# A change to a kernel

A Trainium2 kernel in Tile. Each change is traced through the code before it is run; then its result is given, and at the end why.

## The inputs

From the reference program:

~~~python
kernel_name = 'mk_macaron_d1_jaxref_r4_edfe48'
_drawn_inputs = setup_inputs
def setup_inputs(seed: int=0):
    np.random.seed(seed)
    _w = jnp.asarray
    def _L0_attn_setup():
        import jax, jax.numpy as jnp
        import numpy as np
        B, T, D = (2, 512, 256)
        H = 16
        HD = D // H
        WINDOW = 128
        N_GLOBAL = 1
        SCALE = 1.0 / np.sqrt(HD)
        def _attend_mask(T):
            idx = jnp.arange(T)
            dist = jnp.abs(idx[:, None] - idx[None, :])
            attend = dist <= WINDOW
            glb = idx < N_GLOBAL
            attend = attend | glb[:, None] | glb[None, :]
            return attend
        key = jax.random.key(seed)
        ks = jax.random.split(key, 5)
        scale_w = 1.0 / np.sqrt(D)
        return {'x': jax.random.normal(ks[0], (B, T, D), dtype=jnp.float32), 'Wq': jax.random.normal(ks[1], (D, D), dtype=jnp.float32) * scale_w, 'Wk': jax.random.normal(ks[2], (D, D), dtype=jnp.float32) * scale_w, 'Wv': jax.random.normal(ks[3], (D, D), dtype=jnp.float32) * scale_w, 'Wo': jax.random.normal(ks[4], (D, D), dtype=jnp.float32) * scale_w}
    _L0_attn_in = _L0_attn_setup()
    def _L0_ffn_setup():
        import jax, jax.numpy as jnp
        import numpy as np
        CAPACITY_FACTOR = 1.25
        key = jax.random.key(seed)
        ks = jax.random.split(key, 6)
        B, S, H, E = (4, 1024, 256, 8)
        scale = 1.0 / np.sqrt(H)
        return {'tokens': jax.random.normal(ks[0], (B, S, H), dtype=jnp.float32), 'gate_w': jax.random.normal(ks[1], (E, H), dtype=jnp.float32) * scale, 'w1': jax.random.normal(ks[2], (E, H, H), dtype=jnp.float32) * scale, 'b1': jax.random.normal(ks[3], (E, H), dtype=jnp.float32) * 0.01, 'w2': jax.random.normal(ks[4], (E, H, H), dtype=jnp.float32) * scale, 'b2': jax.random.normal(ks[5], (E, H), dtype=jnp.float32) * 0.01}
    _L0_ffn_in = _L0_ffn_setup()
    _d = {'L0_attn_x': _L0_attn_in['x'], 'L0_attn_Wq': _L0_attn_in['Wq'], 'L0_attn_Wk': _L0_attn_in['Wk'], 'L0_attn_Wv': _L0_attn_in['Wv'], 'L0_attn_Wo': _L0_attn_in['Wo'], 'L0_ffn_gate_w': _L0_ffn_in['gate_w'], 'L0_ffn_w1': _L0_ffn_in['w1'], 'L0_ffn_b1': _L0_ffn_in['b1'], 'L0_ffn_w2': _L0_ffn_in['w2'], 'L0_ffn_b2': _L0_ffn_in['b2']}
    _x0 = _d['L0_attn_x']
    _d['L0_attn_x'] = jax.random.normal(jax.random.fold_in(jax.random.key(seed), 1), (4, 2048, 256), dtype=_x0.dtype)
    del _x0
    return _d
def setup_inputs(seed=0):
    import zlib
    import numpy as np
    out = dict(_drawn_inputs(seed))
    spreads = {}
    factors = {}
    for name, (base, spread) in spreads.items():
        noise = np.random.default_rng([zlib.crc32(name.encode()), seed]).standard_normal(out[name].shape)
        drawn = base * np.exp(spread * noise) if base else spread * noise
        out[name] = jnp.asarray(drawn.astype(out[name].dtype))
    for name, factor in factors.items():
        out[name] = (out[name] * factor).astype(out[name].dtype)
    return out
~~~

## The kernel

This version passes the check below. Parts that the changes do not touch are left out, as marked.

~~~python
from contextlib import ExitStack
import numpy as np
import concourse.bass as bass
import concourse.tile as tile
from concourse import mybir
from concourse.bass import ds
from concourse._compat import with_exitstack
F32 = mybir.dt.float32
F32R = mybir.dt.float32r
I32 = mybir.dt.int32
AF = mybir.ActivationFunctionType
ALU = mybir.AluOpType
AX = mybir.AxisListType
ET = mybir.EngineType
PSUM = bass.MemoryType.PSUM
P = 128
D = 256
H = 16
HD = 16
E = 8
WIN = 128
EPS = 1e-5
SCALE = 0.25
NEG = -1.0e30
ALL = (ET.PE, ET.DVE, ET.Activation, ET.Pool, ET.SP)
C_ID = 0
# ... lines 27 to 32 left out
def constants():
# ... lines 34 to 37 left out
    for h in range(2):
        for j in range(H):
            c[:, C_BD + h * H + j] = (j == 8 * h + p // HD)
    c[:, C_REV:C_REV + E] = E - np.arange(E)
    c[:, C_HM:C_HM + H] = (p[:, None] % H == np.arange(H)[None])
# ... lines 43 to 48 left out
def macaron(ctx: ExitStack, tc: tile.TileContext, x, wq, wk, wqT, wkT, wvT, woT,
            gT, w1T, b1, w2T, b2, cst, out):
    nc = tc.nc
    N = x.shape[0]
    T = 2048
    B = N // T
    NT = N // P
    NCH = N // 512
    CAP = int(1.25 * N / E)
    qD = tc.dram_tile([B * 2 * D, T], F32, name="qD")
    kD = tc.dram_tile([B * 2 * D, T], F32, name="kD")
    qp = tc.dram_tile([B * D, T], F32, name="qp")
# ... lines 61 to 67 stand in the diff
    cs = keep.tile([P, C_N], F32, name="cs")
    nc.sync.dma_start(cs, cst)
    ident = cs[:, C_ID:C_ID + P]
    ones = cs[:, C_ONE:C_ONE + P]
    bdm = cs[:, C_BD:C_BD + 32].rearrange("p (h j) -> p h j", h=2)
# ... lines 73 to 84 stand in the diff
        nc.vector.tensor_tensor(out=l_, in0=src, in1=h_, op=ALU.subtract)
    def kview(w):
        return w.rearrange("(k p) n -> p k n", p=P)
    def layernorm(pool, xt, nt, parts=P, tag=""):
        st = pool.tile([parts, nt, 6], F32, name="st" + tag)
        mv = pool.tile([parts, nt, 2], F32, name="mv" + tag)
        for t in range(nt):
            nc.vector.bn_stats(out=st[:, t, :], in_=xt[:, t, :])
        for t in range(nt):
            nc.vector.bn_aggr(out=mv[:, t, :], in_=st[:, t, :])
        ve = pool.tile([parts, nt], F32, name="ve" + tag)
        r = pool.tile([parts, nt], F32, name="r" + tag)
        tm = pool.tile([parts, nt], F32, name="tm" + tag)
        nc.vector.tensor_scalar(out=ve, in0=mv[:, :, 1], scalar1=EPS, scalar2=None, op0=ALU.add)
        nc.scalar.activation(tm, ve, AF.Ln)
        nc.scalar.activation(r, tm, AF.Exp, scale=-0.5)
        nc.vector.tensor_tensor(out=tm, in0=r, in1=r, op=ALU.mult)
# ... lines 102 to 108 stand in the diff
        return xh
    def mm3(out_, lh, ll, rh, rl, start, stop):
        nc.tensor.matmul(out_, lh, rh, start=start, stop=False)
        nc.tensor.matmul(out_, lh, rl, start=False, stop=False)
        nc.tensor.matmul(out_, ll, rh, start=False, stop=stop)
    class Proj:
        def __init__(self, stack, redo):
            self.redo = redo
            sfx = "r" if redo else ""
            self.w = w = stack.enter_context(tc.tile_pool(name="pw" + sfx, bufs=1))
            self.s = stack.enter_context(tc.tile_pool(name="ps" + sfx, bufs=2))
            self.pp = stack.enter_context(tc.tile_pool(name="pp" + sfx, bufs=1, space=PSUM))
            self.pv = stack.enter_context(tc.tile_pool(name="pv" + sfx, bufs=2, space=PSUM))
            self.pq = stack.enter_context(tc.tile_pool(name="pq" + sfx, bufs=3 if redo else 4, space=PSUM))
            nb = 1 if redo else B
# ... lines 124 to 127 left out
            self.wf = wf = w.tile([P, 2, 776], F32, name="wf")
            wn = w.tile([P, 2, 512], F32, name="wn")
            x0 = w.tile([B, 1, D], F32, name="x0")
            src = x1 if redo else x
            nc.sync.dma_start(x0[:, 0, :], src.rearrange("(b t) d -> b t d", b=B)[:, 0, :])
# ... lines 133 to 142 left out
            pt = self.pq.tile([P, 512], F32, name="qk")
# ... lines 144 to 147 left out
            pr = self.pq.tile([P, 512], F32, name="qk")
# ... lines 149 to 159 left out
            ah = w.tile([P, B, 2, 32], F32R, name="ah")
            al = w.tile([P, B, 2, 32], F32R, name="al")
# ... lines 162 to 175 left out
            else:
                for b in range(B):
                    nc.sync.dma_start(aD[b * P:(b + 1) * P, 0:64], f32(ah[:, b]).rearrange("p k n -> p (k n)"))
                    nc.sync.dma_start(aD[b * P:(b + 1) * P, 64:128], f32(al[:, b]).rearrange("p k n -> p (k n)"))
# ... lines 180 to 183 left out
        def chunk(self, b, cc):
            redo = self.redo
            s = self.s
            tok = ds(b * T + cc * 512, 512)
            crow = ds(b * (4 * P) + cc * P, P)
            cols = ds(cc * 512, 512)
            vb = 0 if redo else b
            xt = s.tile([P, 4, D], F32, name="xt")
            src = x1 if redo else x
            nc.sync.dma_start(xt, src[tok, :].rearrange("(t p) d -> p t d", p=P))
            if not redo:
                nc.gpsimd.dma_start(x1[tok, :].rearrange("(t p) d -> p t d", p=P), xt)
            xh = layernorm(s, xt, 4)
            px = self.pp.tile([P, 2, 512], F32, name="px")
            for t in range(4):
                for k in range(2):
                    nc.tensor.transpose(px[:, k, t * P:(t + 1) * P], xh[:, t, k * P:(k + 1) * P], ident)
            xT_h = s.tile([P, 2, 512], F32R, name="xT_h")
            xT_l = s.tile([P, 2, 512], F32R, name="xT_l")
# ... lines 203 to 211 stand in the diff
                    tk = slice(t * P, (t + 1) * P)
# ... lines 213 to 219 stand in the diff
            for m in range(4):
                pq = self.pq.tile([P, 512], F32, name="qk")
                for k in range(2):
                    mk = slice(m * P, (m + 1) * P)
                    mm3(pq, self.qk_h[:, k, mk], self.qk_l[:, k, mk], xT_h[:, k, :], xT_l[:, k, :],
                        k == 0, k == 1)
                th = s.tile([P, 512], F32R, name="th", bufs=3)
                tl = s.tile([P, 512], F32R, name="tl", bufs=3)
                split(th, tl, pq)
                dst = (qD if m < 2 else kD).rearrange("(b h l d) t -> b l h d t", h=H, l=2, d=HD)
                hs = slice(8 * (m % 2), 8 * (m % 2) + 8)
                for l, tt in enumerate((th, tl)):
                    nc.sync.dma_start(dst[ds(b, 1), l, hs, :, cols], f32(tt))
                if m < 2:
                    tp = s.tile([P, 16, 32], F32, name="tp")
                    nc.gpsimd.tensor_copy(tp, f32(th).rearrange("p (g i) -> p i g", i=16))
                    nc.sync.dma_start(qp[ds(b * D + m * P, P), cols], tp.rearrange("p i g -> p (i g)"))
    def route(pool, psum, lg, name):
        bc = lambda a: a.unsqueeze(2).to_broadcast([P, NT, E])
        bce = lambda a: a.unsqueeze(1).to_broadcast([P, NT, E])
        red = pool.tile([P, NT], F32, name="red")
        pr = pool.tile([P, NT, E], F32, name="pr")
        wt = pool.tile([P, NT, E], F32, name="wt")
        t0 = pool.tile([P, NT, E], F32, name="t0")
        o1 = pool.tile([P, NT, E], F32, name="o1")
        TT = nc.vector.tensor_tensor
        TR = nc.vector.tensor_reduce
        TR(out=red, in_=lg, op=ALU.max, axis=AX.X)
        TT(out=pr, in0=lg, in1=bc(red), op=ALU.subtract)
        nc.scalar.activation(pr, pr, AF.Exp)
        TR(out=red, in_=pr, op=ALU.add, axis=AX.X)
        nc.vector.reciprocal(red, red)
        TT(out=pr, in0=pr, in1=bc(red), op=ALU.mult)
        for k in range(2):
            src = pr if k == 0 else wt
            TR(out=red, in_=src, op=ALU.max, axis=AX.X)
            TT(out=t0, in0=src, in1=bc(red), op=ALU.is_ge)
            TT(out=t0, in0=t0, in1=bce(rev), op=ALU.mult)
            TR(out=red, in_=t0, op=ALU.max, axis=AX.X)
            TT(out=t0 if k else o1, in0=t0, in1=bc(red), op=ALU.is_equal)
            if k == 0:
                nc.vector.scalar_tensor_tensor(out=wt, in0=o1, scalar=-4.0, in1=pr, op0=ALU.mult, op1=ALU.add)
        TT(out=o1, in0=o1, in1=t0, op=ALU.add)
        TT(out=wt, in0=pr, in1=o1, op=ALU.mult)
        cnt = pool.tile([P, E], F32, name="cnt")
        TR(out=cnt, in_=o1.rearrange("p t e -> p e t"), op=ALU.add, axis=AX.X)
        pc = psum.tile([P, E], F32, name="pc")
        nc.tensor.matmul(pc, ones, cnt, start=True, stop=True)
        kp = pool.tile([P, E], F32, name="kp")
        nc.vector.tensor_scalar(out=kp, in0=pc, scalar1=float(CAP), scalar2=None, op0=ALU.is_le)
        fl = pool.tile([1, 1], I32, name="fl")
        TR(out=fl, in_=kp[0:1, :], op=ALU.max, axis=AX.X)
        v = nc.values_load(fl[0:1, 0:1], engines=ALL, min_val=0, max_val=1,
                           skip_runtime_bounds_check_because="a comparison's result, 0 or 1")
        return v, wt, kp
    def ffn(wt, kp, src, dst):
        with ExitStack() as st:
            w = st.enter_context(tc.tile_pool(name="fw", bufs=1))
            s = st.enter_context(tc.tile_pool(name="fs", bufs=1))
            ps = st.enter_context(tc.tile_pool(name="fp", bufs=2, space=PSUM))
# ... lines 280 to 292 left out
            with tc.For_i(0, NT, 1) as i:
# ... lines 294 to 297 left out
                xh = layernorm(s, acc, 1, tag="f")
                px = ps.tile([P, 2, P], F32, name="fx")
                for k in range(2):
                    nc.tensor.transpose(px[:, k, :], xh[:, 0, k * P:(k + 1) * P], ident)
                xT = s.tile([P, 2, P], F32, name="fxT")
                nc.vector.tensor_copy(xT, px)
                for e in range(E):
# ... lines 305 to 310 left out
                                             start=(k == 0), stop=(k == 1))
                        nc.scalar.activation(z[:, f, :], ph[:, f, :], AF.Identity, bias=b1s[:, e, f:f + 1])
                    nc.scalar.activation(ez, z, AF.Exp, scale=-1.0)
                    nc.vector.tensor_scalar(out=ez, in0=ez, scalar1=1.0, scalar2=None, op0=ALU.add)
                    nc.vector.reciprocal(ez, ez)
                    nc.vector.tensor_tensor(out=z, in0=z, in1=ez, op=ALU.mult)
                    py = ps.tile([P, D], F32, name="fy")
                    for k in range(2):
                        nc.tensor.matmul(py, z[:, k, :], w2s[:, e, k, :], start=(k == 0), stop=False)
                    nc.tensor.matmul(py, ones[0:1, :], b2s[:, e, :], start=False, stop=True)
# ... lines 321 to 326 stand in the diff
            pj.chunk(c // 4, c % 4)
# ... lines 328 to 338 stand in the diff
                pj = Proj(st2, True)
                with tc.For_i(0, B, 1) as ib:
                    pj.batch(ib)
                    with tc.For_i(0, 4, 1) as ic:
# ... lines 343 to 369 stand in the diff
        mx_tiles = {}
        ef = {}
        def load_khm(hh, qc):
            b, hf = divmod(hh, 2)
            lo, hi = max(0, 512 * qc - P), min(T, 512 * qc + 640)
            t_ = b2_.tile([P, 768], F32R, name="khm")
            src = kD.rearrange("(b h l d) t -> b l h d t", h=H, l=2, d=HD)[b, 0, 8 * hf:8 * hf + 8, :, lo:hi]
            nc.sync.dma_start(f32(t_[:, lo - (512 * qc - P):hi - (512 * qc - P)]), src)
            kh_tiles[hh, qc] = t_
        def load_bd(hh, sc):
            b, hf = divmod(hh, 2)
            t_ = bd_t[sc % 3]
            src = qp[b * D + hf * P:b * D + (hf + 1) * P, :].rearrange("r (c i g) -> r c i g", c=4, g=32)
            g0 = 16 * (sc % 2)
            for j in range(8):
                r = slice(j * HD, (j + 1) * HD)
                nc.sync.dma_start(f32(t_[r, r, :]), src[r, sc // 2, :, g0:g0 + 16])
        def max_group(hh, g):
            if g == 0:
                load_khm(hh, 0)
                load_bd(hh, 0)
                load_bd(hh, 1)
            if g % 16 == 0 and g // 16 + 2 < 8:
                load_bd(hh, g // 16 + 2)
            if g % 32 == 8 and g < 96:
# ... lines 395 to 440 stand in the diff
            vb = b2_.tile([P, D], F32, name="v0b")
            nc.gpsimd.dma_start(vb, vD[b * 4 * P:b * 4 * P + 1, 0:D].to_broadcast([P, D]))
            v0[b] = vb
            TR = nc.vector.tensor_reduce
            TT = nc.vector.tensor_tensor
            m1 = b2_.tile([P, H], F32, name="m1")
            TR(out=m1, in_=sq[:, b].rearrange("p t h -> p h t"), op=ALU.max, axis=AX.X)
            px = p_x.tile([P, 512], F32, name="px")
            nc.tensor.transpose(px[0:H, 0:P], m1, ident)
            m2 = b2_.tile([H, 1], F32, name="m2")
            TR(out=m2, in_=px[0:H, 0:P], op=ALU.max, axis=AX.X)
            dg = b2_.tile([H, H], F32, name="dg")
            nc.vector.tensor_scalar(out=dg, in0=ident[0:H, 0:H], scalar1=m2, scalar2=None, op0=ALU.mult)
            px = p_x.tile([P, 512], F32, name="px")
            nc.tensor.matmul(px[:, 0:H], ones[0:H, :], dg, start=True, stop=True)
            p0 = b2_.tile([P, 16, H], F32, name="p0", bufs=1)
            TT(out=p0, in0=sq[:, b], in1=px[:, 0:H].unsqueeze(1).to_broadcast([P, 16, H]), op=ALU.subtract)
            nc.scalar.activation(p0, p0, AF.Exp, scale=SCALE)
            TR(out=m1, in_=p0.rearrange("p t h -> p h t"), op=ALU.add, axis=AX.X)
            px = p_x.tile([P, 512], F32, name="px")
# ... lines 461 to 483 stand in the diff
            b, u = divmod(U, 4)
            kt = kp_t[sq_]
            cols = slice(1024 * sq_, 1024 * sq_ + 1024)
            for pr in range(2):
                for s in range(2):
                    r = (b * H + 4 * u + 2 * pr + s) * 32
                    q = 64 * s
                    nc.sync.dma_start(f32(kt[q:q + 32, pr, :]), kD[r:r + 32, cols])
                    nc.sync.dma_start(f32(kt[q + 32:q + 48, pr, :]), kD[r:r + 16, cols])
# ... lines 493 to 499 stand in the diff
                    q = 64 * s
                    nc.sync.dma_start(f32(qt[q:q + 16, pr, :]), qD[r:r + 16, :])
                    nc.sync.dma_start(f32(qt[q + 16:q + 48, pr, :]), qD[r:r + 32, :])
            units[U] = qt
        def load_v(b, c):
            nc.gpsimd.dma_start(vt_t[c][:, :, 0:HD, :].rearrange("p t d h -> p t (d h)"),
                                vD[(4 * b + c) * P:(4 * b + c + 1) * P, :].rearrange("p (t n) -> p t n", t=4))
        def load_m(U):
            b, u = divmod(U, 4)
            qt = f32(units[U])
            for pr in range(2):
                r = b * H + 4 * u + 2 * pr
                nc.sync.dma_start(bass.AP(qt.tensor, qt.offset + 48 * 2 * T + pr * T, [[64 * 2 * T, 2], [1, T]]),
                                  mD[r:r + 2, :])
        pt_tiles = {}
        pv_tiles = {}
        aq = {}
        def scores(U, kb, heads):
            kt = kp_of[U, kb // 8]
            qt = units[U]
            k0 = P * (kb % 8)
            q0 = max(0, P * (kb - 1))
            q1 = min(T, P * (kb + 2))
# ... lines 523 to 536 stand in the diff
            if kb > 0:
                nc.gpsimd.affine_select(out=pt[:, :, 0:P], in_=pt[:, :, 0:P], pattern=[[0, 4], [1, P]],
                                        compare_op=ALU.is_ge, fill=0.0, base=0, channel_multiplier=-1)
            if kb < 15:
                nc.gpsimd.affine_select(out=pt[:, :, 2 * P:3 * P], in_=pt[:, :, 2 * P:3 * P],
                                        pattern=[[0, 4], [-1, P]],
                                        compare_op=ALU.is_ge, fill=0.0, base=0, channel_multiplier=1)
        def values(U, kb):
            pt = pt_tiles.pop(kb)
            vt = vt_t[kb // 4]
            u = U % 4
            q0 = max(0, P * (kb - 1))
            q1 = min(T, P * (kb + 2))
            while q0 < q1:
                qb = q0 // 512
                e = min(q1, 512 * (qb + 1))
                first = kb == max(0, 4 * qb - 1)
                last = kb == min(15, 4 * qb + 4)
                if first:
                    pvt = p_v.tile([P, 512], F32, name="pv")
                    pv_tiles[qb] = pvt
                pv = pv_tiles[qb]
                c0 = q0 - P * (kb - 1)
                for h in range(4):
                    nc.tensor.matmul(pv[32 * h:32 * h + 32, q0 - 512 * qb:e - 512 * qb],
                                     vt[:, kb % 4, :, 4 * u + h], pt[:, h, c0:c0 + e - q0],
                                     start=first, stop=last, skip_group_check=True,
                                     tile_position=(0, 32 * h))
                if last:
                    norm(U, qb)
                q0 = e
# ... lines 568 to 574 stand in the diff
                aq[b, qb] = at
            at = aq[b, qb]
            def body():
                px = p_x.tile([P, 512], F32, name="px")
                for t in range(4):
                    nc.tensor.transpose(px[:, t * P:(t + 1) * P], ps_[:, t * P:(t + 1) * P], ident)
                pxv = px.rearrange("p (t h e) -> p t h e", t=4, h=4)
                e_ = ef[b, qb]
                sl = slice(4 * u, 4 * u + 4)
                TT = nc.vector.tensor_tensor
                lt = b2_.tile([P, 4, 4], F32, name="lt")
                TT(out=lt, in0=pxv[:, :, :, 16], in1=e_[:, :, 0, sl], op=ALU.mult)
                TT(out=lt, in0=lt, in1=e_[:, :, 1, sl], op=ALU.add)
                nc.vector.reciprocal(lt, lt)
                TT(out=e_[:, :, :, sl], in0=e_[:, :, :, sl], in1=lt.unsqueeze(2).to_broadcast([P, 4, 2, 4]),
                   op=ALU.mult)
                bc = lambda a: a.unsqueeze(3).to_broadcast([P, 4, 4, HD])
                TT(out=at[:, :, sl, :], in0=pxv[:, :, :, 0:HD], in1=bc(e_[:, :, 0, sl]), op=ALU.mult)
                tmp = b2_.tile([P, 4, 4, HD], F32, name="tmp")
                vb = v0[b].rearrange("p (e h) -> p h e", e=HD)[:, sl, :]
                nc.gpsimd.tensor_tensor(out=tmp, in0=vb.unsqueeze(1).to_broadcast([P, 4, 4, HD]),
                                        in1=bc(e_[:, :, 1, sl]), op=ALU.mult)
# ... lines 597 to 604 stand in the diff
            def s1():
                at = aq[b, qb].rearrange("p t h e -> p t (h e)")
                if qb == 0 and tp == 0:
                    nc.vector.tensor_copy(aq[b, qb][0:1, 0], o0[b].rearrange("p (e h) -> p h e", e=HD))
                px = p_x.tile([P, 512], F32, name="px")
                pxv = px.rearrange("p (t k n) -> p t k n", t=2, k=2)
                for t in range(2):
                    for k in range(2):
                        nc.tensor.transpose(pxv[:, t, k, :], at[:, 2 * tp + t, k * P:(k + 1) * P], ident)
                ah = b2_.tile([P, 2, 2, P], F32R, name="ah")
                al = b2_.tile([P, 2, 2, P], F32R, name="al")
                split(ah, al, pxv)
                xr = b2_.tile([P, 2, D], F32, name="xr", bufs=1)
                nc.sync.dma_start(xr, x1[tok:tok + 256, :].rearrange("(t p) d -> p t d", p=P))
                stt.update(ah=ah, al=al, xr=xr)
            def s2():
                px = p_x.tile([P, 512], F32, name="px")
                for t in range(2):
# ... lines 623 to 629 stand in the diff
            def s3():
                px = p_x.tile([P, 512], F32, name="px")
                pxv = px.rearrange("p (t k n) -> p t k n", t=2, k=2)
                for t in range(2):
                    for k in range(2):
# ... lines 635 to 651 stand in the diff
        load_q(0)
        for g in range(NG):
            max_group(0, g)
# ... lines 655 to 682 stand in the diff
                    load_q(U + 1)
                    load_k(U + 1, 0)
                if kb == 15 and U + 1 < NU:
                    load_m(U + 1)
# ... lines 687 to 699 stand in the diff
        v, wt, kp = route(rp, rps, LG2, "2")
        with tc.If(v > 0):
            ffn(wt, kp, out, out)
_INS = ['x', 'wq', 'wk', 'wqT', 'wkT', 'wvT', 'woT', 'gT', 'w1T', 'b1', 'w2T', 'b2', 'cst']
def layouts(i):
    a = {k: np.asarray(v) for k, v in i.items()}
    x = a['L0_attn_x']
    d = {
        'x': x.reshape(-1, x.shape[-1]),
        'wq': a['L0_attn_Wq'], 'wk': a['L0_attn_Wk'],
        'wqT': a['L0_attn_Wq'].T, 'wkT': a['L0_attn_Wk'].T,
        'wvT': a['L0_attn_Wv'].T, 'woT': a['L0_attn_Wo'].T,
        'gT': a['L0_ffn_gate_w'].T,
        'w1T': a['L0_ffn_w1'].transpose(0, 2, 1),
        'w2T': a['L0_ffn_w2'].transpose(0, 2, 1),
        'b1': a['L0_ffn_b1'].reshape(E, 2, P).transpose(2, 0, 1),
# ... lines 716 to 719 left out
def kernel(**inputs):
# ... lines 721 to 726 left out
    for name in _INS:
        a = arrays_in[name]
        arrays[f"in_{name}_dram"] = a
        args.append(nc.dram_tensor(f"in_{name}_dram", a.shape, mybir.dt.from_np(a.dtype), kind="ExternalInput").ap())
    args.append(nc.dram_tensor("out_0_dram", (shape[0] * shape[1], shape[2]), F32, kind="ExternalOutput").ap())
# ... lines 732 to 735 left out
~~~

## The check

Each version is built for the chip and then run in the instruction-level simulator with its race detector on. The run must end, and the outputs must be finite and agree with the reference within bounds. A version can fail by a data race, a semaphore race, a deadlock, NaN or inf, wrong values, a read of memory that it has not written, or a refusal by the build. The simulator fills memory that was never written with NaN and refuses most reads of bytes that still belong to an earlier tile. Tile gives a tile its slot at its first write; tiles of one tag take their slots in the order in which the code first writes them, while other ready work may be reordered; a deadlock over slots is found when the kernel is built. The race detector takes semaphore waits and drains, with what follows from them, as order. Queue order serves between TensorE's matmuls and transposes, except in the row-tile case below; on another engine it does not order a compute instruction's write after an earlier compute instruction's read, whatever the distance. It also counts as data races, when nothing orders them, two engines on one PSUM bank and 32-partition quadrant, reads included; two matmuls from different row tiles of one tiling mode into one bank and quadrant; and two Pool instructions in which different Q7 cores both read or both write the same 16 partitions, the cores being counted from each operand's start partition. A wait on an engine's compute instruction covers its earlier compute instructions. Most reads of SBUF or PSUM bytes last written under another tensor's name are refused, padding included.

## Change 1, to the kernel above

~~~diff
--- before.py
+++ after.py
@@ -61,7 +61,7 @@
     vD = tc.dram_tile([NCH * P, 4 * D], F32, name="vD")
     x1 = tc.dram_tile([N, D], F32, name="x1")
     mD = tc.dram_tile([B * H, T], F32, name="mD")
-    gD = tc.dram_tile([NCH * P, 160], F32, name="gD")
+    gD = tc.dram_tile([NCH * P, 128], F32, name="gD")
     aD = tc.dram_tile([B * P, 128], F32, name="aD")
     wD = tc.dram_tile([NT * P, E], F32, name="wD")
     keep = ctx.enter_context(tc.tile_pool(name="keep", bufs=1))
@@ -73,12 +73,12 @@
     rev = cs[:, C_REV:C_REV + E]
     band = cs[:, C_BAND:C_BAND + 272]
     hm = cs[:, C_HM:C_HM + H]
-    gsm = keep.tile([P, NT, 40], F32, name="gsm")
+    gsm = keep.tile([P, NT, 32], F32, name="gsm")
     LG2 = keep.tile([P, NT, E], F32, name="LG2")
     wo_h = keep.tile([P, 2, D], F32R, name="wo_h")
     wo_l = keep.tile([P, 2, D], F32R, name="wo_l")
-    gw_h = keep.tile([P, 2, E], F32R, name="gw_h")
-    gw_l = keep.tile([P, 2, E], F32R, name="gw_l")
+    gw2 = keep.tile([P, 2, 2 * E], F32R, name="gw2")
+    gwz = keep.tile([P, 2, 2 * E], F32R, name="gwz")
     f32 = lambda a: a.bitcast(F32)
     def split(h_, l_, src):
         nc.scalar.copy(h_, src)
@@ -102,7 +102,7 @@
         nc.vector.tensor_tensor(out=tm, in0=tm, in1=ve, op=ALU.mult)
         nc.vector.tensor_scalar(out=tm, in0=tm, scalar1=-0.5, scalar2=1.5, op0=ALU.mult, op1=ALU.add)
         nc.vector.tensor_tensor(out=r, in0=r, in1=tm, op=ALU.mult)
-        xh = pool.tile([parts, nt, D], F32, name="xh" + tag)
+        xh = pool.tile([parts, nt, D], F32, name="xh" + tag, bufs=1 if tag else None)
         for t in range(nt):
             nc.vector.tensor_scalar(out=xh[:, t, :], in0=xt[:, t, :], scalar1=mv[:, t, 0:1],
                                     scalar2=r[:, t:t + 1], op0=ALU.subtract, op1=ALU.mult)
@@ -203,9 +203,10 @@
             split(xT_h, xT_l, px)
             vst = s.tile([P, 4, HD, H], F32, name="vst")
             if redo:
-                gs = s.tile([P, 4, 40], F32, name="gs")
+                gs = s.tile([P, 4, 32], F32, name="gs")
             else:
                 gs = gsm[:, 4 * (4 * b + cc):4 * (4 * b + cc) + 4, :]
+                lg = lg1[:, 4 * (4 * b + cc):4 * (4 * b + cc) + 4, :]
             for t in range(4):
                 pv = self.pv.tile([P, 512], F32, name="pv")
                 for k in range(2):
@@ -213,7 +214,11 @@
                     mm3(pv[:, 0:296], xT_h[:, k, tk], xT_l[:, k, tk], self.vm_h[:, vb, k, :],
                         self.vm_l[:, vb, k, :], k == 0, k == 1)
                 nc.scalar.copy(vst[:, t].rearrange("p d h -> p h d"), pv[:, 0:256].rearrange("p (h d) -> p h d", d=HD))
-                nc.vector.tensor_copy(gs[:, t, :], pv[:, 256:296])
+                if redo:
+                    nc.vector.tensor_copy(gs[:, t, :], pv[:, 264:296])
+                else:
+                    nc.vector.tensor_copy(lg[:, t, :], pv[:, 256:264])
+                    nc.vector.tensor_copy(gs[:, t, :], pv[:, 264:296])
             nc.sync.dma_start(vD[crow, :], vst.rearrange("p t d h -> p (t d h)"))
             if redo:
                 nc.sync.dma_start(gD[crow, :], gs.rearrange("p t n -> p (t n)"))
@@ -321,6 +326,10 @@
                     nc.vector.scalar_tensor_tensor(out=acc[:, 0, :], in0=py, scalar=wti[:, e:e + 1],
                                                    in1=acc[:, 0, :], op0=ALU.mult, op1=ALU.add)
                 nc.sync.dma_start(dst[ds(i * P, P), :], acc[:, 0, :])
+    TABLES = "natural_log_exp_and_others"
+    nc.scalar.preload_act_table_set(TABLES)
+    lgp = ExitStack()
+    lg1 = lgp.enter_context(tc.tile_pool(name="lgp", bufs=1)).tile([P, NT, E], F32, name="lg1")
     with ExitStack() as st:
         pj = Proj(st, False)
         for c in range(NCH):
@@ -328,11 +337,13 @@
         wof = pj.w.tile([P, 2, D], F32, name="wof")
         nc.sync.dma_start(wof, kview(woT))
         split(wo_h, wo_l, wof)
-        split(gw_h, gw_l, pj.wf[:, :, 768:776])
+        nc.vector.memset(f32(gwz), 0.0)
+        split(gw2[:, :, 0:E], gw2[:, :, E:2 * E], pj.wf[:, :, 768:776])
+        nc.scalar.copy(gwz[:, :, 0:E], pj.wf[:, :, 768:776])
     with ExitStack() as st:
         rp = st.enter_context(tc.tile_pool(name="rp", bufs=1))
         rps = st.enter_context(tc.tile_pool(name="rps", bufs=1, space=PSUM))
-        v, wt, kp = route(rp, rps, gsm[:, :, 0:E], "1")
+        v, wt, kp = route(rp, rps, lg1, "1")
         with tc.If(v > 0):
             ffn(wt, kp, x1, x1)
             with ExitStack() as st2:
@@ -343,27 +354,31 @@
                         pj.chunk(ib, ic)
             nc.sync.dma_start(gsm.rearrange("p (c t) n -> p c (t n)", t=4),
                               gD.rearrange("(c p) n -> p c n", p=P))
+    lgp.close()
+    nc.scalar.preload_act_table_set(TABLES)
     with ExitStack() as st:
         bp = st.enter_context(tc.tile_pool(name="bp", bufs=1))
         b2_ = st.enter_context(tc.tile_pool(name="b2_", bufs=2))
         b3_ = st.enter_context(tc.tile_pool(name="b3_", bufs=3))
         p_s = st.enter_context(tc.tile_pool(name="p_s", bufs=3, space=PSUM))
         p_v = st.enter_context(tc.tile_pool(name="p_v", bufs=2, space=PSUM))
-        p_m = st.enter_context(tc.tile_pool(name="p_m", bufs=2, space=PSUM))
-        p_x = st.enter_context(tc.tile_pool(name="p_x", bufs=1, space=PSUM))
+        p_x = st.enter_context(tc.tile_pool(name="p_x", bufs=3, space=PSUM))
         NH = 2 * B
         NG = T // 16
         kp_t = [bp.tile([P, 2, 1024], F32R, name=f"kp{i}") for i in range(2)]
+        qt_t = [bp.tile([P, 2, T], F32R, name=f"qt{i}") for i in range(2)]
         bd_t = [bp.tile([P, P, 16], F32R, name=f"bd{i}") for i in range(3)]
         vt_t = [bp.tile([P, 4, 32, H], F32, name=f"vt{i}") for i in range(4)]
         for t_ in kp_t:
             nc.vector.memset(f32(t_), 1.0)
+        for t_ in qt_t:
+            nc.vector.memset(f32(t_), 0.0)
         for t_ in bd_t:
             nc.gpsimd.memset(f32(t_), 0.0)
         for t_ in vt_t:
             nc.vector.memset(t_[:, :, HD:2 * HD, :], 1.0)
-        s0 = gsm[:, :, 24:40].rearrange("p (b t) h -> p b t h", b=B)
-        sq = gsm[:, :, 8:24].rearrange("p (b t) h -> p b t h", b=B)
+        s0 = gsm[:, :, 16:32].rearrange("p (b t) h -> p b t h", b=B)
+        sq = gsm[:, :, 0:16].rearrange("p (b t) h -> p b t h", b=B)
         nc.vector.memset(s0[:, :, 0, :], NEG)
         nc.vector.memset(s0[0:1, :, 1, :], NEG)
         kh_tiles = {}
@@ -395,46 +410,77 @@
                 load_khm(hh, g // 32 + 1)
             if g % 32 == 0:
                 mxt = b2_.tile([P, 32], F32, name="mx")
-                mx_tiles[hh] = mxt
+                mx_tiles[hh, g // 32] = mxt
             lo = max(0, 16 * g - WIN)
             hi = min(T, 16 * g + 16 + WIN)
             off = lo - (16 * g - WIN)
             n = hi - lo
             k0 = lo - (512 * (g // 32) - P)
-            pm = p_m.tile([P, 512], F32, name="pm")
+            pm = p_x.tile([P, 512], F32, name="px")
             nc.tensor.matmul(pm[:, 0:n], bd_t[g // 16 % 3][:, :, g % 16], kh_tiles[hh, g // 32][:, k0:k0 + n],
                              start=True, stop=True)
             jk = b2_.tile([P, 272], F32, name="jk")
             nc.vector.tensor_tensor_reduce(out=jk[:, 0:n], in0=pm[:, 0:n], in1=band[:, off:off + n], scale=1.0,
                                            scalar=NEG, op0=ALU.add, op1=ALU.max,
-                                           accum_out=mx_tiles[hh][:, g % 32:g % 32 + 1])
+                                           accum_out=mx_tiles[hh, g // 32][:, g % 32:g % 32 + 1])
             if g % 32 == 31:
-                max_finish(hh, g // 32)
+                qc = g // 32
+                def fin1():
+                    max_finish2(hh, qc, max_finish(hh, qc))
+                if hh == 0:
+                    fin1()
+                else:
+                    add_chain([fin1])
         def max_finish(hh, qc):
             b, hf = divmod(hh, 2)
             px = p_x.tile([P, 512], F32, name="px")
-            nc.tensor.transpose(px[0:32, 0:P], mx_tiles[hh], ident)
+            nc.tensor.transpose(px[0:32, 0:P], mx_tiles[hh, qc], ident)
             ng = b2_.tile([32, P], F32R, name="ng")
             nc.scalar.mul(ng, px[0:32, 0:P], -1.0)
             rows = mD[b * H + hf * 8:b * H + hf * 8 + 8, qc * 512:(qc + 1) * 512]
             nc.sync.dma_start(rows.rearrange("h (g i) -> g h i", i=16), f32(ng).rearrange("g (h i) -> g h i", i=16))
+            return rows
+        def max_finish2(hh, qc, rows):
+            b, hf = divmod(hh, 2)
             mr = b2_.tile([8, 512], F32, name="mr", bufs=1)
             nc.sync.dma_start(mr, rows)
-            py = p_x.tile([P, 512], F32, name="px")
-            for t in range(4):
-                nc.tensor.transpose(py[:, t * 8:(t + 1) * 8], mr[:, t * P:(t + 1) * P], ident[0:8, 0:8])
-            if hf == 0:
-                e_ = b2_.tile([P, 4, 2, H], F32, name="ef", bufs=10)
-                ef[b, qc] = e_
-            nm = py[:, 0:32].rearrange("p (t h) -> p t h", t=4)
-            sl = slice(hf * 8, hf * 8 + 8)
-            a = s0[:, b, 4 * qc:4 * qc + 4, sl]
-            e_ = ef[b, qc]
-            mt = b2_.tile([P, 4, 8], F32, name="mt")
-            nc.vector.scalar_tensor_tensor(out=mt, in0=a, scalar=-1.0, in1=nm, op0=ALU.mult, op1=ALU.min)
-            nc.vector.tensor_tensor(out=e_[:, :, 0, sl], in0=mt, in1=nm, op=ALU.subtract)
-            nc.vector.tensor_tensor(out=e_[:, :, 1, sl], in0=mt, in1=a, op=ALU.add)
-            nc.scalar.activation(e_[:, :, :, sl], e_[:, :, :, sl], AF.Exp, scale=SCALE)
+            def f():
+                py = p_x.tile([P, 512], F32, name="px")
+                for t in range(4):
+                    nc.tensor.transpose(py[:, t * 8:(t + 1) * 8], mr[:, t * P:(t + 1) * P], ident[0:8, 0:8])
+                if hf == 0:
+                    e_ = b2_.tile([P, 4, 2, H], F32, name="ef", bufs=10)
+                    ef[b, qc] = e_
+                nm = py[:, 0:32].rearrange("p (t h) -> p t h", t=4)
+                sl = slice(hf * 8, hf * 8 + 8)
+                a = s0[:, b, 4 * qc:4 * qc + 4, sl]
+                e_ = ef[b, qc]
+                mt = b2_.tile([P, 4, 8], F32, name="mt")
+                nc.vector.scalar_tensor_tensor(out=mt, in0=a, scalar=-1.0, in1=nm, op0=ALU.mult, op1=ALU.min)
+                nc.vector.tensor_tensor(out=e_[:, :, 0, sl], in0=mt, in1=nm, op=ALU.subtract)
+                nc.vector.tensor_tensor(out=e_[:, :, 1, sl], in0=mt, in1=a, op=ALU.add)
+                nc.scalar.activation(e_[:, :, :, sl], e_[:, :, :, sl], AF.Exp, scale=SCALE)
+            if hh == 0:
+                f()
+            else:
+                add_chain([f], wait=3)
+        chains = []
+        now = [0]
+        def add_chain(stages, wait=1, gap=2, lane=None):
+            chains.append([now[0] + wait, list(stages), gap, lane])
+        def run_chain():
+            lanes = set()
+            for ch in chains:
+                if ch[3] in lanes:
+                    continue
+                if ch[3] is not None:
+                    lanes.add(ch[3])
+                if ch[0] <= now[0]:
+                    ch[1].pop(0)()
+                    ch[0] = now[0] + ch[2]
+                    if not ch[1]:
+                        chains.remove(ch)
+                    return
         o0 = {}
         v0 = {}
         def token0(b):
@@ -461,23 +507,34 @@
             nc.tensor.matmul(px[:, 32:32 + H], ones, m1, start=True, stop=True)
             rl = b2_.tile([P, H], F32, name="rl")
             nc.vector.reciprocal(rl, px[:, 32:32 + H])
-            px = p_x.tile([P, 512], F32, name="px")
-            for k in range(2):
-                for t in range(16):
-                    nc.tensor.matmul(px[:, k * H:(k + 1) * H], vt_t[t // 4][:, t % 4, 8 * k:8 * k + 8, :].rearrange("p d h -> p (d h)"), p0[:, t, :],
-                                     start=(t == 0), stop=(t == 15))
-            ot = b2_.tile([P, 2, H], F32, name="ot")
-            TT(out=ot, in0=px[:, 0:32].rearrange("p (k h) -> p k h", k=2),
-               in1=rl.unsqueeze(1).to_broadcast([P, 2, H]), op=ALU.mult)
-            TT(out=ot, in0=ot, in1=hm.unsqueeze(1).to_broadcast([P, 2, H]), op=ALU.mult)
-            oc = b2_.tile([P, 2], F32, name="oc")
-            TR(out=oc, in_=ot, op=ALU.add, axis=AX.X)
-            px = p_x.tile([P, 512], F32, name="px")
-            for k in range(2):
-                nc.tensor.transpose(px[0:1, k * P:(k + 1) * P], oc[:, k:k + 1], ident)
-            orow = b2_.tile([1, D], F32, name="orow")
-            nc.vector.tensor_copy(orow, px[0:1, 0:D])
-            o0[b] = orow
+            hold = {}
+            def part(i):
+                def f():
+                    if i == 0:
+                        px = p_x.tile([P, 512], F32, name="px")
+                        hold[0] = px
+                    px = hold[0]
+                    for t in range(4 * (i % 4), 4 * (i % 4) + 4):
+                        k = i // 4
+                        nc.tensor.matmul(px[:, k * H:(k + 1) * H],
+                                         vt_t[t // 4][:, t % 4, 8 * k:8 * k + 8, :].rearrange("p d h -> p (d h)"),
+                                         p0[:, t, :], start=(t == 0), stop=(t == 15))
+                return f
+            def fin():
+                px = hold[0]
+                ot = b2_.tile([P, 2, H], F32, name="ot")
+                TT(out=ot, in0=px[:, 0:32].rearrange("p (k h) -> p k h", k=2),
+                   in1=rl.unsqueeze(1).to_broadcast([P, 2, H]), op=ALU.mult)
+                TT(out=ot, in0=ot, in1=hm.unsqueeze(1).to_broadcast([P, 2, H]), op=ALU.mult)
+                oc = b2_.tile([P, 2], F32, name="oc")
+                TR(out=oc, in_=ot, op=ALU.add, axis=AX.X)
+                px = p_x.tile([P, 512], F32, name="px")
+                for k in range(2):
+                    nc.tensor.transpose(px[0:1, k * P:(k + 1) * P], oc[:, k:k + 1], ident)
+                orow = b2_.tile([1, D], F32, name="orow")
+                nc.vector.tensor_copy(orow, px[0:1, 0:D])
+                o0[b] = orow
+            add_chain([part(i) for i in range(8)] + [fin], gap=1)
         units = {}
         kp_of = {}
         def load_k(U, sq_):
@@ -493,7 +550,7 @@
             kp_of[U, sq_] = kt
         def load_q(U):
             b, u = divmod(U, 4)
-            qt = b2_.tile([P, 2, T], F32R, name="qp_")
+            qt = qt_t[U % 2]
             for pr in range(2):
                 for s in range(2):
                     r = (b * H + 4 * u + 2 * pr + s) * 32
@@ -523,14 +580,14 @@
             o = q0 - P * (kb - 1)
             n = q1 - q0
             if 0 in heads:
-                ptile = b3_.tile([P, 4, 384], F32, name="pt")
+                ptile = b3_.tile([P, 4, 384], F32, name="pt", bufs=4)
                 pt_tiles[kb] = ptile
             pt = pt_tiles[kb]
             for h in heads:
                 pr, s = divmod(h, 2)
                 ss = p_s.tile([P, 512], F32, name="ss")
-                nc.tensor.matmul(ss[:, 0:n], kt[64 * s:64 * s + 49, pr, k0:k0 + P],
-                                 qt[64 * s:64 * s + 49, pr, q0:q1], start=True, stop=True)
+                nc.tensor.matmul(ss[:, 0:n], kt[64 * s:64 * s + 64, pr, k0:k0 + P],
+                                 qt[64 * s:64 * s + 64, pr, q0:q1], start=True, stop=True)
                 nc.scalar.activation(pt[:, h, o:o + n], ss[:, 0:n], AF.Exp, scale=SCALE)
         def mask(kb):
             pt = pt_tiles[kb]
@@ -568,7 +625,7 @@
         def norm(U, qb):
             b, u = divmod(U, 4)
             pv = pv_tiles.pop(qb)
-            ps_ = b2_.tile([P, 512], F32, name="pvs")
+            ps_ = b2_.tile([P, 512], F32, name="pvs", bufs=1)
             nc.vector.tensor_copy(ps_, pv)
             if u == 0:
                 at = b2_.tile([P, 4, H, HD], F32, name="aq", bufs=5)
@@ -597,8 +654,8 @@
                 nc.gpsimd.tensor_tensor(out=at[:, :, sl, :], in0=at[:, :, sl, :], in1=tmp, op=ALU.add)
                 if u == 3:
                     for tp in range(2):
-                        todo.extend(out_stages(b, qb, tp))
-            todo.append(body)
+                        add_chain(out_stages(b, qb, tp), gap=1, lane="o")
+            add_chain([body])
         def out_stages(b, qb, tp):
             tok = b * T + qb * 512 + tp * 256
             stt = {}
@@ -623,7 +680,7 @@
                     for k in range(2):
                         mm3(px[:, t * D:(t + 1) * D], stt["ah"][:, t, k, :], stt["al"][:, t, k, :],
                             wo_h[:, k, :], wo_l[:, k, :], k == 0, k == 1)
-                x2 = b2_.tile([P, 2, D], F32, name="x2")
+                x2 = b2_.tile([P, 2, D], F32, name="x2", bufs=1)
                 nc.vector.tensor_tensor(out=x2, in0=px.rearrange("p (t d) -> p t d", t=2), in1=stt["xr"], op=ALU.add)
                 nc.gpsimd.dma_start(out[tok:tok + 256, :].rearrange("(t p) d -> p t d", p=P), x2)
                 stt["xh"] = layernorm(b2_, x2, 2, tag="o")
@@ -635,17 +692,27 @@
                         nc.tensor.transpose(pxv[:, t, k, :], stt["xh"][:, t, k * P:(k + 1) * P], ident)
                 ah = b2_.tile([P, 2, 2, P], F32R, name="ah")
                 al = b2_.tile([P, 2, 2, P], F32R, name="al")
-                split(ah, al, pxv)
+                split(ah.rearrange("p k t n -> p t k n"), al.rearrange("p k t n -> p t k n"), pxv)
                 stt.update(ah=ah, al=al)
             def s4():
                 px = p_x.tile([P, 512], F32, name="px")
+                for k in range(2):
+                    nc.tensor.matmul(px[0:16, 0:256], gw2[:, k, :], stt["ah"][:, k].rearrange("p t n -> p (t n)"),
+                                     start=(k == 0), stop=False)
+                for k in range(2):
+                    nc.tensor.matmul(px[0:16, 0:256], gwz[:, k, :], stt["al"][:, k].rearrange("p t n -> p (t n)"),
+                                     start=False, stop=(k == 1))
+                gt = b2_.tile([16, 256], F32, name="gt")
+                nc.vector.tensor_copy(gt, px[0:16, 0:256])
+                stt["gt"] = gt
+            def s5():
+                px = p_x.tile([P, 512], F32, name="px")
                 for t in range(2):
-                    for k in range(2):
-                        mm3(px[:, t * E:(t + 1) * E], stt["ah"][:, t, k, :], stt["al"][:, t, k, :],
-                            gw_h[:, k, :], gw_l[:, k, :], k == 0, k == 1)
-                nc.vector.tensor_copy(LG2[:, tok // P:tok // P + 2, :], px[:, 0:2 * E].rearrange("p (t e) -> p t e", e=E))
-            return [s1, s2, s3, s4]
-        todo = []
+                    nc.tensor.transpose(px[:, t * 16:(t + 1) * 16], stt["gt"][:, t * P:(t + 1) * P], ident[0:16, 0:16])
+                nc.vector.tensor_reduce(out=LG2[:, tok // P:tok // P + 2, :],
+                                        in_=px[:, 0:32].rearrange("p (t l e) -> p t e l", t=2, l=2),
+                                        op=ALU.add, axis=AX.X)
+            return [s1, s2, s3, s4, s5]
         for c in range(4):
             load_v(0, c)
         load_k(0, 0)
@@ -655,28 +722,34 @@
         load_m(0)
         token0(0)
         NU = 4 * B
-        pend = None
+        pend = []
         for U in range(NU):
             b, u = divmod(U, 4)
             hh = U // 2
             for kb in range(16):
                 stp = (U % 2) * 16 + kb
-                lo_, hi_ = (min(NG, (stp + i) * NG // 28) for i in (0, 1))
+                lo_, hi_ = (min(NG, (stp + i) * NG // 26) for i in (0, 1))
                 gl = list(range(lo_, hi_)) if hh + 1 < NH else []
-                scores(U, kb, [0, 1])
-                if pend is not None:
-                    values(*pend)
-                for g in gl[:2]:
-                    max_group(hh + 1, g)
-                scores(U, kb, [2, 3])
+                gl = [lambda g=g: max_group(hh + 1, g) for g in gl]
+                scores(U, kb, [0])
+                if gl:
+                    gl.pop(0)()
+                scores(U, kb, [1])
+                if gl:
+                    gl.pop(0)()
+                if len(pend) == 2:
+                    values(*pend.pop(0))
+                scores(U, kb, [2])
+                if gl:
+                    gl.pop(0)()
+                run_chain()
+                scores(U, kb, [3])
                 mask(kb)
-                pend = (U, kb)
-                if todo:
-                    todo.pop(0)()
-                for g in gl[2:]:
-                    max_group(hh + 1, g)
-                if todo and u != 3:
-                    todo.pop(0)()
+                pend.append((U, kb))
+                for g in gl:
+                    g()
+                run_chain()
+                now[0] += 1
                 if kb == 1:
                     load_k(U, 1)
                 if kb == 9 and U + 1 < NU:
@@ -687,13 +760,15 @@
                 if u == 3 and b + 1 < B and kb in (5, 9, 13):
                     load_v(b + 1, kb // 4 - 1)
                 if u == 0 and b > 0:
-                    if kb == 0:
+                    if kb == 2:
                         load_v(b, 3)
-                    if kb == 2:
                         token0(b)
-        values(*pend)
-        while todo:
-            todo.pop(0)()
+        for pd in pend:
+            values(*pd)
+        while chains:
+            run_chain()
+            run_chain()
+            now[0] += 1
     with ExitStack() as st:
         rp = st.enter_context(tc.tile_pool(name="rp2", bufs=1))
         rps = st.enter_context(tc.tile_pool(name="rps2", bufs=1, space=PSUM))
~~~

### Trace

1. The diff hunk by hunk.
 - `gD` goes from 160 to 128 columns and `gsm` from 40 to 32. `gw_h`/`gw_l` become `gw2`/`gwz` of `[P, 2, 16]`.
 - `layernorm`: `xh` gets `bufs=1` when tagged.
 - `chunk`: the logits go to `lg1`, the other 32 columns to `gs`.
 - A table preload comes twice, and a pool `lgp` holds `lg1`.
 - The weight split is changed, and `route` takes `lg1`.
 - PSUM: `p_m` is gone and `p_x` has 3 slots. Fixed `qt_t` tiles are added, and the `gsm` slices shift by 8.
 - `max_group` uses tag `px`. `mx_tiles` is keyed `(hh, qc)`, and the finish work is deferred through `add_chain`/`run_chain`.
 - `token0`: its value matmuls and its end become a chain of nine stages.
 - `scores` contracts over 64 rows, and `pt` has `bufs=4`. `pvs` and `x2` have `bufs=1`.
 - The gate is computed transposed (`s4`, `s5`). The main loop is interleaved anew, with `values` two steps behind.

2. Column arithmetic. `pv[:, 256:264]` and `pv[:, 264:296]` are 8 and 32 columns. 4·32 = 128 matches `gD`. `s0` at 16:32 and `sq` at 0:16 are the old 24:40 and 8:24 less 8. `lg1` is written for all 64 tiles before `route` reads it. This closes.

3. Gate. `ah` is now `[P, k, t, n]`, so `stt["ah"][:, k]` is 256 contiguous columns. Rows 0-7 receive gh·ah + gh·al, and rows 8-15 receive gl·ah + 0, since `gwz[:, :, E:]` is zero. `s5` transposes `[16, 128]` blocks and sums over l. The values match the old three-term sum.

4. Scores over 64 rows. `kt` rows 48-63 are 1.0 from the memset. `qt_t` rows 49-63 are 0.0, and row 48 comes from `load_m`. The added products are 1·0, so this closes.

5. Space. PSUM: 3 + 2 + 3 = 8 banks.
 - SBUF in the attention phase: `bp` is 16384 + 32768 + 24576 + 32768 = 106496, and `pt` is 4·6144 = 24576.
 - The `b2_` tiles come to about 64384, and `keep` to about 16928 if `cs` is its six named parts.
 - The sum is about 212384 bytes against 208 KiB = 212992, the usable size that the Trainium skill gives as approximate.
 - The change itself adds 128 bytes: +6144 (`pt`) +2048 (`gt`) +128 (gate weights) −2048 each for `gsm`, `pvs`, `x2`, `xho`. No refusal follows from it.

6. Does the second-behind `values` break `load_v`? `values(U, 3)` runs at kb = 5 before `load_v(b+1, 0)`. The last `values` of a batch runs at kb = 1, before `load_v(b, 3)` at kb = 2. This closes.

7. Is `mD` written before `load_m` at stp 31? The last group g = 127 falls at stp 25 (26·128//26 = 128). Its `fin1` is due at stp 26. For U = 3 that is n = 16·3+10 = 58: call A runs an out stage, call B runs `fin1`. `load_m` follows at n = 63. This closes for that trip.

8. Do the chains keep up in U = 4, where out stages, `token0` and `fin1` meet? `run_chain` runs one stage per call, the first eligible in list order, and it is called twice (A, B) per step n. B = 4, so U = 4 exists. Out chains share lane "o", with five stages each and gap 1.
 - n = 55: body of (U = 3, qb 0) adds O1, O2. n = 56-60: O1.s1 to s5; O3, O4 are added at 59; O2.s1 is call B of 60.
 - n = 61-64: O2.s2 to s5; O5, O6 are added at 63; O3.s1 is call B of 64.
 - n = 65-68: O3.s2 to s5; O7, O8 are added at 66; O4.s1 is call B of 68. At the end of 66 `token0(1)` adds T, due 68.
 - n = 69, 70, 71: A runs O4.s2, s3, s4; B runs T0, T1, T2. At n = 70, `norm` adds body0, and stp 6 has groups 29..33, so g = 31 adds `fin1` for qc 0, behind T and body0.
 - n = 72: O4.s5, then O5.s1. n = 73-75: O5.s2-s4 with T3, T4, T5. n = 76: O5.s5, O6.s1.
 - n = 77-79: O6.s2-s4 with T6, T7, T8. n = 80: O6.s5, O7.s1. n = 81: O7.s2, body0. n = 82: O7.s3, `fin1` for qc 0.
 So `max_finish(3, 0)` is emitted at n = 82, not at 71.

9. What does that delay hold? `mxt = b2_.tile([P, 32], F32, name="mx")` has two slots. For hh = 3, qc 0 starts at stp 0, qc 1 at stp 6, and qc 2 at g = 64, stp 13 (13·128//26 = 64), which is n = 77. The first write of the third tile is the `accum_out=mx_tiles[hh, g // 32][:, ...]` of g = 64. Its slot must come from qc 0. That tile is released only after `nc.tensor.transpose(px[0:32, 0:P], mx_tiles[hh, qc], ident)`, emitted at n = 82.

10. Could that transpose be moved ahead as ready work? It writes a fresh `px`, and `max_group` now uses the same tag: `pm = p_x.tile([P, 512], F32, name="px")`. Tiles of one tag are first written in code order. Ahead of the transpose stand the `px` of g = 64, 65, 66 and those of all later groups up to n = 82.
 - g = 64's matmul can take a slot, but its `tensor_tensor_reduce` cannot run without the mx slot, so that `px` is not released. g = 65 and 66 write the same mx tile and stay held likewise.
 - The third slot is held by `hold[0]` of T, written since n = 69. Its remaining matmuls and the read in `fin` that follows them need no new `px`, so T may free it, and g = 66 then takes it.
 - All three `px` slots now wait for mx(qc 2), which waits for the transpose of mx(qc 0), which waits for a `px` slot. That is a closed cycle.

11. Does slot policy or timing open the cycle? A free-pool choice does not help, since all three tiles are unreleasable. The emission order is fixed by Python, so no schedule avoids it. In the old code `max_finish` ran inline at g = 31, and `pm` had its own pool.

12. Remaining places. `pvs` with `bufs=1`: `norm` for qb 1 at n = 74 precedes body0 at n = 81, a further hold on a slot by later code, but `body` itself needs only `px`. `x2`, `xr` and `xho` with one slot are serialized by the lane. The preload's legality is not shown by the printed lines.

13. Ranking. The slot cycle among `mx` and `px` in U = 4 is certain and is found at build. No earlier fault was found: values, bytes and banks all close. The forecast is a deadlock over slots, met while the kernel is scheduled.

Verdict before the run: it deadlocks (chance of passing: 6 in 100).

### Result

The version deadlocked.

~~~text
DeadlockException: Deadlock detected!
Tile v0b_14300 (needed by I-14301, InstDMACopy from kernel.py::488) is waiting for a slot of tag 'v0b' (without tag= or offset=, a tile's tag is its name) of pool 'b2_' (bufs=2); all of that tag's slots are held by v0b_10704, v0b_7108.
Tile pvs_7620 (needed by I-7621, InstTensorCopy from kernel.py::629) is waiting for a slot of tag 'pvs' (without tag= or offset=, a tile's tag is its name) of pool 'b2_' (bufs=1); all of that tag's slots are held by pvs_7339.
Tile pv_7792 (needed by I-7793, InstMatmult from kernel.py::618) is waiting for a slot of tag 'pv' (without tag= or offset=, a tile's tag is its name) of pool 'p_v' (bufs=2); all of that tag's slots are held by pv_7255, pv_7513.
Tile pt_7913 (needed by I-7916, InstActivation from kernel.py::591) is waiting for a slot of tag 'pt' (without tag= or offset=, a tile's tag is its name) of pool 'b3_' (bufs=4); all of that tag's slots are held by pt_7660, pt_7710, pt_7764, pt_7852.
Tile ss_7946 (needed by I-7947, InstMatmult from kernel.py::589) is waiting for a slot of tag 'ss' (without tag= or offset=, a tile's tag is its name) of pool 'p_s' (bufs=3); all of that tag's slots are held by ss_7914, ss_7921, ss_7932.
Tile mx_7776 (needed by I-7780, InstCustomDveAnt from kernel.py::423) is waiting for a slot of tag 'mx' (without tag= or offset=, a tile's tag is its name) of pool 'b2_' (bufs=2); all of that tag's slots are held by mx_6912, mx_7375.
Tile px_7804 (needed by I-7805, InstMatmult from kernel.py::111) is waiting for a slot of tag 'px' (without tag= or offset=, a tile's tag is its name) of pool 'p_x' (bufs=3); all of that tag's slots are held by px_7777, px_7784, px_7800.
Tile xr_8029 (needed by I-8030, InstDMACopy from kernel.py::675) is waiting for a slot of tag 'xr' (without tag= or offset=, a tile's tag is its name) of pool 'b2_' (bufs=1); all of that tag's slots are held by xr_7762.
[cut]
~~~

## Trying a fix

Steps 8 to 10 found it: mx_7776, of g = 64, waits on mx_6912 and mx_7375 while px_7777, px_7784 and px_7800 hold the px slots. The message is cut. The transpose that frees an mx tile must be emitted inline, which costs no bytes.

~~~diff
--- before.py
+++ after.py
@@ -426,6 +426,7 @@
             if g % 32 == 31:
                 qc = g // 32
+                rows = max_finish(hh, qc)
                 def fin1():
-                    max_finish2(hh, qc, max_finish(hh, qc))
+                    max_finish2(hh, qc, rows)
                 if hh == 0:
                     fin1()
~~~

Each mx tile is now transposed before the next group's px, and its mD rows precede load_m; the stages keep their counts. pvs with bufs=1 still makes norm at n = 74 wait for body0 at n = 81. The px tiles ahead of body0 belong to groups, token0 and batch 0 output, none of which needs that pvs, so no cycle follows. Space is unchanged. A numeric or race fault hidden by the deadlock is the remaining risk. Chance of passing: 77 in 100.

The patched version passed the check.

The pass confirms that emitting `max_finish` inline cures the slot cycle for the check; the patched version was not run on a chip. It gives up the deferral of the transpose, the negation and the `mD` write, and keeps that of the `mr` load and `f`. "must be emitted inline" is too strong: emission before g = 64's `tensor_tensor_reduce` would do.

## Why change 1 failed

The rule that decides is that tiles of one tag are first written in code order, as the check states it, and that a slot returns only after its holder's last use. A last use that itself needs a slot of a shared tag can therefore never be reached when work ahead of it in the code waits for the slot that it frees and holds every slot of the shared tag. Before the change `max_finish` ran inline at the end of each 32 groups, and `pm` had a pool of its own, `p_m`.

On a chip. The build stops while the instructions are being ordered, so no program exists and nothing reaches a chip.

The trace in hindsight. Steps 8 to 10 decided it, and their schedule holds when recounted.

Step 12 is false in "`body` itself needs only `px`": it also takes `lt` and `tmp`. The hold on `pvs` that it names is real. By count it remains in the patched version, where `body0` still runs at n = 81, after the `pvs` write of n = 74. The pass shows that it closes no cycle by itself.

Step 5's `cs` size rests on a guess. The patched version, with the same buffers and preloads, settles the doubts about space and the preload.

To carry over. When inline work that frees a slot is moved to a deferred queue, simulate the queue step by step at its busiest point, and check that the freeing stage is emitted before the first write that needs its slot, or at least before the work that waits for that slot has taken every slot of a tag that the freeing stage needs too.
